# A change to a kernel

A Trainium2 kernel in Tile. Each change is traced through the code before it is run; then its result is given, and at the end why.

## The inputs

From the reference program:

~~~python
kernel_name = 'mk_decoder_postln_d2_seqx_r4_39d455'
~~~

The reference program's inputs, by name, type and shape:

~~~text
x: float32 [8, 256, 256]
ctx_768: float32 [8, 77, 192]
L0_attn_W_in: float32 [1024, 256]
L0_attn_conv_w: float32 [512, 4]
L0_attn_conv_b: float32 [512]
L0_attn_W_xproj: float32 [544, 512]
L0_attn_D: float32 [512]
L0_attn_W_out: float32 [256, 512]
L0_xattn_Wq: float32 [256, 1024]
L0_xattn_Wk: float32 [192, 1024]
L0_xattn_Wv: float32 [192, 1024]
L0_xattn_Wo: float32 [1024, 256]
L0_xattn_bo: float32 [256]
L0_ffn_w12: float32 [8, 512, 256]
L0_ffn_w3: float32 [8, 256, 256]
L0_ffn_shared_w1: float32 [1024, 256]
L0_ffn_shared_w2: float32 [1024, 256]
L0_ffn_shared_w3: float32 [256, 1024]
L0_ffn_router_w: float32 [8, 256]
L0_ffn_expert_bias: float32 [8]
L1_attn_w_qkv: float32 [768, 256]
L1_attn_w_out: float32 [256, 256]
L1_attn_b_out: float32 [256]
L1_xattn_Wq: float32 [256, 1024]
L1_xattn_Wk: float32 [192, 1024]
L1_xattn_Wv: float32 [192, 1024]
L1_xattn_Wo: float32 [1024, 256]
L1_xattn_bo: float32 [256]
L1_ffn_g_info: float32 [12, 2, 256]
L1_ffn_W_qkv: float32 [256, 768]
L1_ffn_W_proj: float32 [256, 256]
L1_ffn_b_proj: float32 [256]
~~~

## The kernel

This version passes the check below. Parts that the changes do not touch are left out, as marked.

~~~python
from contextlib import ExitStack
import numpy as np
import concourse.bass as bass
import concourse.tile as tile
from concourse import bass_isa, mybir
from concourse._compat import with_exitstack
from concourse.masks import make_identity
F32 = mybir.dt.float32
U32 = mybir.dt.uint32
I32 = mybir.dt.int32
AF = mybir.ActivationFunctionType
ALU = mybir.AluOpType
AX = mybir.AxisListType
PSUM = bass.MemoryType.PSUM
P = 128
NB, SEQ, D = 8, 256, 256
NT = NB * SEQ
NBLK = NT // P
NCTX, DCTX = 77, 192
EPS = 1e-5
BIG = 1e30
REG = 5
NXB = 39
WEX = 1536
_CONST = {}
# ... lines 26 to 31 left out
NCONST = _at
def pool_of(tc, **kw):
    if kw.get("space") != bass.MemoryType.DRAM:
        kw["reuse_waits"] = "tile"
    return tc.tile_pool(**kw)
@with_exitstack
def decoder_kernel(ctx: ExitStack, tc: tile.TileContext, a: dict, out: bass.AP):
# ... lines 39 to 44 left out
    ident = const.tile([P, P], F32, name="ident")
    make_identity(nc, ident)
    ones = const.tile([P, P], F32, name="ones")
    nc.gpsimd.memset(ones, 1.0)
    nhalf = const.tile([P, 256], F32, name="nhalf")
    nc.gpsimd.memset(nhalf, -0.5)
    n_evac = [0]
    def evac(dst, src):
        n_evac[0] += 1
        if n_evac[0] % 2:
            nc.scalar.copy(dst, src)
        else:
            nc.vector.tensor_copy(dst, src)
    def bank(pool, tag):
        return pool.tile([P, 512], F32, tag=tag, name=f"ps_{tag}")
    def bcast(t, axis, shape):
        return t.unsqueeze(axis).to_broadcast(shape)
    def transposed(tr, x_b, xT_s, half):
        for kc in range(2):
            for j in range(2):
                nc.tensor.transpose(
                    tr[:, kc * 256 + j * P : kc * 256 + (j + 1) * P],
                    x_b[:, j, kc * P : (kc + 1) * P],
                    ident,
                )
        nc.scalar.copy(
            xT_s[:, :, half * 256 : (half + 1) * 256], tr.rearrange("p (k t) -> p k t", k=2)
        )
    def norm(o_ps, x_b, dst):
        r = lnp.tile([P, 2, D], F32, tag="r", name="r")
        nc.vector.tensor_tensor(r, o_ps.rearrange("p (j d) -> p j d", j=2), x_b, ALU.add)
        normed(r, dst)
    def normed(r, dst):
        st = lnp.tile([P, 2, 6], F32, tag="st", name="st")
        mv = lnp.tile([P, 2, 2], F32, tag="mv", name="mv")
# ... lines 80 to 82 left out
        rstd = lnp.tile([P, 2], F32, tag="rstd", name="rstd")
# ... lines 84 to 90 left out
    def with_bias(x_b, bias):
        xb = lnp.tile([P, 2, D], F32, tag="xb", name="xb")
        nc.gpsimd.tensor_tensor(xb, x_b, bcast(bias, 1, [P, 2, D]), ALU.add)
        return xb
    def new_x():
        return (
            xpool.tile([P, 4, D], F32, tag="x", name="x_s"),
            xpool.tile([P, 2, 512], F32, tag="xT", name="xT_s"),
        )
    def weight(pool, src, k, n, p=P):
        t = pool.tile([P, 2048], F32, tag="w", name="w")
        v = t[:p, : k * n].rearrange("p (k n) -> p k n", k=k)
        nc.sync.dma_start(out=v, in_=src.rearrange("(k p) n -> p k n", p=p))
        return v
    def mamba(xs, W, cv):
        w_in, w_bc, w_dt, w_out = W
        with pool_of(tc, name="m1", bufs=1) as m1, pool_of(
            tc, name="m2", bufs=2
        ) as m2, pool_of(tc, name="mps", bufs=2, space=PSUM) as mps:
            done, xc, sz, y = [], {}, {}, {}
            def one():
                return mps.tile([P, 512], F32, tag="one", name="one")
            def pair():
                return mps.tile([P, 2, 512], F32, tag="pair", name="pair", bufs=3)
            def turn_in(s):
                x_s, xT_s = xs[s]
                for half in range(2):
                    transposed(one(), x_s[:, half * 2 : half * 2 + 2, :], xT_s, half)
            def project(s):
                xT_s = xs[s][1]
                xc[s], sz[s] = [], []
                for c2 in range(4):
                    ps = pair()
                    for i in range(2):
                        c = c2 * 2 + i
# ... lines 126 to 130 left out
                    if c2 >= 2:
                        z = m2.tile([P, 2, 512], F32, tag="sz", name="sz", bufs=4)
                        nc.scalar.activation(z, ps, AF.Silu)
                        sz[s].append(z)
                        continue
                    xp = m2.tile([P, 4, SEQ + 3], F32, tag="xp", name="xp")
                    nc.gpsimd.memset(xp[:, :, 0:3], 0.0)
                    nc.scalar.copy(xp[:, :, 3:], ps.rearrange("p i (b t) -> p (i b) t", b=2))
                    acc = m2.tile([P, 4, SEQ], F32, tag="acc", name="acc")
# ... lines 140 to 150 left out
                    t = m2.tile([P, 2, 512], F32, tag="xc", name="xc", bufs=4)
                    nc.scalar.activation(
                        t, acc.rearrange("p (i b) t -> p i (b t)", i=2), AF.Silu
                    )
                    xc[s].append(t)
            def state(s):
                ps = one()
                for c in range(4):
                    nc.tensor.matmul(
                        ps[:32, :], w_bc[:, c, :], xc[s][c // 2][:, c % 2, :],
                        start=c == 0, stop=c == 3,
                    )
                sh = m1.tile([32, 512], F32, tag="sh", name="sh")
                nc.vector.stream_shuffle(sh, ps[:32, :], [(i + 16) % 32 for i in range(32)])
                bc_p = m1.tile([32, 512], F32, tag="bc_p", name="bc_p")
                nc.vector.tensor_tensor(bc_p, ps[:32, :], sh, ALU.mult)
                return bc_p
            def state_sums(bc_p):
                ps = one()
                nc.tensor.matmul(ps, ones[:16, :], bc_p[:16, :], start=True, stop=True)
                bc = m1.tile([P, 512], F32, tag="bc", name="bc")
                nc.scalar.copy(bc, ps)
                return bc
            def steps(s, c2):
                ps = pair()
                for i in range(2):
                    c = c2 * 2 + i
# ... lines 178 to 182 left out
                e = m2.tile([P, 2, 512], F32, tag="e", name="e")
# ... lines 184 to 186 left out
            def gated(s, c2, ps, e, bc):
                nc.scalar.activation(e, e, AF.Ln, bias=1.0)
                t = m2.tile([P, 2, 512], F32, tag="y", name="y", bufs=3)
                nc.vector.scalar_tensor_tensor(t, ps, 0.0, e, ALU.max, ALU.add)
                nc.gpsimd.tensor_tensor(t, t, bcast(bc, 1, [P, 2, 512]), ALU.mult)
                for i in range(2):
                    c = c2 * 2 + i
                    nc.vector.scalar_tensor_tensor(
                        t[:, i], t[:, i], cv[:, c, 5:6], xc[s][c2][:, i], ALU.add, ALU.mult
                    )
                nc.gpsimd.tensor_tensor(t, t, sz[s][c2], ALU.mult)
                y.setdefault(s, []).append(t)
            def outputs(s, half):
                if half == 0:
                    done.append(new_x())
                n_s = done[s][0]
                o = one()
# ... lines 204 to 212 left out
            def turn_out(s, half, ps):
                n_s, nT_s = done[s]
                transposed(ps, n_s[:, half * 2 : half * 2 + 2, :], nT_s, half)
# ... lines 216 to 232 left out
        return done, [
            lambda ps, half=half: turn_out(3, half, ps) for half in range(2)
        ]
    def cross(xs, W, bias, ctxT, at_unit, after, tail):
        wv, wo, wk, wqT = W
        H8 = 8 * NCTX
        NCH = 5
        LAST = H8 - 4 * P
        NU = 2 * NB
        with ExitStack() as st:
            c1 = st.enter_context(pool_of(tc, name="c1", bufs=1))
            cps = st.enter_context(pool_of(tc, name="cps", bufs=2, space=PSUM))
            dram = st.enter_context(pool_of(tc, name="cd", bufs=1, space=bass.MemoryType.DRAM))
            ud = [dram.tile([16, NCTX, D], F32, name=f"ud{b}") for b in range(NB)]
            KTs, Ms, ps_u, pTs, os_, Us = {}, {}, {}, {}, {}, {}
            done = []
            def mm():
                return cps.tile([P, 512], F32, tag="mm", name="mm")
            def pair():
                return cps.tile([P, 2, 512], F32, tag="sc", name="sc", bufs=3)
            def x_of(b):
                s, half = divmod(b, 2)
                return (xs[s][0][:, half * 2 : half * 2 + 2, :],
                        xs[s][1][:, :, half * 256 : (half + 1) * 256])
            def weighted_values(g, c0):
                VT = c0.tile([P, 4, NB * NCTX], F32, tag="VT", name="VT")
                for i in range(4):
                    ps, hp = pair(), g * 4 + i
                    for q in range(2):
                        for kc in range(2):
                            nc.tensor.matmul(
                                ps[:, q, : 4 * NCTX], wv[:, kc, hp * P : (hp + 1) * P],
                                ctxT[:, kc, q * 4 * NCTX : (q + 1) * 4 * NCTX],
                                start=kc == 0, stop=kc == 1,
                            )
                    evac(
                        VT[:, i].rearrange("p (q n) -> p q n", q=2), ps[:, :, : 4 * NCTX]
                    )
                for c in range(NCH):
                    lo, hi = c * P, min((c + 1) * P, NB * NCTX)
                    m = hi - lo
                    U = c0.tile([P, 8, D], F32, tag="U", name="U", bufs=2)
                    for i2 in range(2):
                        ps = pair()
                        for i in range(2):
                            for k in range(2):
                                hp = g * 4 + i2 * 2 + i
                                nc.tensor.matmul(
                                    ps[:m, k, i * D : (i + 1) * D],
                                    VT[k * 64 : (k + 1) * 64, i2 * 2 + i, lo:hi],
                                    wo[k * 64 : (k + 1) * 64, hp, :],
                                    start=True, stop=True, tile_position=(k * 64, 0),
                                )
                        evac(
                            U[:m, i2 * 4 : i2 * 4 + 4].rearrange("p (i k) d -> p k i d", k=2),
                            ps[:m].rearrange("p k (i d) -> p k i d", i=2),
                        )
                    for b in range(lo // NCTX, (hi - 1) // NCTX + 1):
                        n0, n1 = max(lo - b * NCTX, 0), min(hi - b * NCTX, NCTX)
                        r = b * NCTX - lo
                        nc.sync.dma_start(
                            out=ud[b][g * 8 : (g + 1) * 8, n0:n1].rearrange("h n d -> n h d"),
                            in_=U[r + n0 : r + n1],
                        )
            def load_U(b):
                U = Us[b] = c2.tile([P, 2, NCH, D], F32, tag="Ub", name="Ub")
                rows = ud[b].rearrange("h n d -> (h n) d")
                for g in range(2):
                    nc.sync.dma_start(
                        out=U[:, g, 0:4],
                        in_=rows[g * H8 : g * H8 + 4 * P].rearrange("(c p) d -> p c d", p=P),
                    )
                    nc.sync.dma_start(
                        out=U[:LAST, g, 4], in_=rows[g * H8 + 4 * P : (g + 1) * H8]
                    )
            def keys(q, part):
                if part == 0:
                    KTs[q] = c1.tile([P, 8, 2 * NCTX], F32, tag="KT", name="KT")
                ps = pair()
                for i in range(4):
                    hp = part * 4 + i
                    for kc in range(2):
                        nc.tensor.matmul(
                            ps[:, i // 2, i % 2 * 2 * NCTX : (i % 2 + 1) * 2 * NCTX],
                            wk[:, kc, hp * P : (hp + 1) * P],
                            ctxT[:, kc, q * 2 * NCTX : (q + 1) * 2 * NCTX],
                            start=kc == 0, stop=kc == 1,
                        )
                nc.scalar.activation(
                    KTs[q][:, part * 4 : part * 4 + 4].rearrange("p (a i) n -> p a (i n)", a=2),
                    ps[:, :, : 4 * NCTX], AF.Copy, scale=0.125,
                )
            def weighted_keys(q, g):
                M = Ms[q, g] = c1.tile([P, 8, 2, 2 * NCTX], F32, tag="M", name="M", bufs=3)
                for i in range(4):
                    ps, hp = pair(), g * 4 + i
                    for kc in range(2):
                        for k in range(2):
                            nc.tensor.matmul(
                                ps[:, k, kc * 2 * NCTX : (kc + 1) * 2 * NCTX],
                                wqT[k * 64 : (k + 1) * 64, hp, kc * P : (kc + 1) * P],
                                KTs[q][k * 64 : (k + 1) * 64, hp, :],
                                start=True, stop=True, tile_position=(k * 64, 0),
                            )
                    nc.scalar.copy(
                        M[:, i * 2 : i * 2 + 2].rearrange("p k c n -> p k (c n)"),
                        ps[:, :, : 4 * NCTX],
                    )
            def scores(u):
                b, g = divmod(u, 2)
                M, xT_b = Ms[b // 2, g], x_of(b)[1]
                at = b % 2 * NCTX
                for j in range(2):
                    sc = pair()
                    for kc in range(2):
                        for a in range(2):
                            nc.tensor.matmul(
                                sc[:, a, : 4 * NCTX], xT_b[:, kc, j * P : (j + 1) * P],
                                M[:, a * 4 : a * 4 + 4, kc, at : at + NCTX],
                                start=kc == 0, stop=kc == 1,
                            )
                    sv = sc[:, :, : 4 * NCTX].rearrange("p a (i n) -> p a i n", i=4)
                    nmx = c2.tile([P, 2, 4], F32, tag="nmx", name="nmx", bufs=3)
                    nc.vector.tensor_reduce(nmx, sv, AX.X, ALU.max, negate=True)
                    p = pbuf[(2 * u + j) % 4]
                    nc.vector.tensor_tensor(
                        p[:, :H8].rearrange("p (a i n) -> p a i n", a=2, i=4), sv,
                        bcast(nmx, 3, [P, 2, 4, NCTX]), ALU.add,
                    )
                    nc.scalar.activation(p[:, :H8], p[:, :H8], AF.Exp)
                    pv = p[:, :H8].rearrange("p (h n) -> p h n", h=8)
                    sm = c2.tile([P, 8], F32, tag="sm", name="sm", bufs=3)
                    nc.vector.tensor_reduce(sm, pv, AX.X, ALU.add)
                    nc.vector.reciprocal(sm, sm)
                    nc.gpsimd.tensor_tensor(pv, pv, bcast(sm, 2, [P, 8, NCTX]), ALU.mult)
                    ps_u[u, j] = p
            def turn(u):
                pT = pTs[u] = c2.tile([P, NCH, SEQ], F32, tag="pT", name="pT")
                for j in range(2):
                    p = ps_u.pop((u, j))
                    tr = pair().rearrange("p a t -> p (a t)")
                    for c in range(NCH):
                        nc.tensor.transpose(
                            tr[:, c * P : (c + 1) * P], p[:, c * P : (c + 1) * P], ident
                        )
                    evac(
                        pT[:, :, j * P : (j + 1) * P],
                        tr[:, : NCH * P].rearrange("p (c t) -> p c t", c=NCH),
                    )
            def outputs(u):
                b, g = divmod(u, 2)
                if g == 0:
                    os_[b] = mm()
                o, pT = os_[b], pTs.pop(u)
                for j in range(2):
                    for c in range(NCH):
                        n = P if c < 4 else LAST
                        nc.tensor.matmul(
                            o[:, j * D : (j + 1) * D], pT[:n, c, j * P : (j + 1) * P],
                            Us[b][:n, g, c], start=g == 0 and j == 0 and c == 0,
                            stop=g == 1 and j == 1 and c == NCH - 1,
                        )
                if g == 0:
                    return
                s, half = divmod(b, 2)
                if half == 0:
                    done.append(new_x())
                xb = with_bias(x_of(b)[0], bias)
                norm(os_.pop(b), xb, done[s][0][:, half * 2 : half * 2 + 2, :])
            def turn_x(b, ps):
                s, half = divmod(b, 2)
                n_s, nT_s = done[s]
                transposed(ps, n_s[:, half * 2 : half * 2 + 2, :], nT_s, half)
            with pool_of(tc, name="c0", bufs=1) as c0:
                for g in range(2):
                    weighted_values(g, c0)
                    for piece in tail[g : g + 1]:
                        piece(mm())
            for piece in tail[2:]:
                piece(mm())
            c2 = st.enter_context(pool_of(tc, name="c2", bufs=2))
            pbuf = []
            for i in range(4):
                p = c2.tile([P, NCH * P], F32, name=f"p{i}", bufs=1)
                nc.gpsimd.memset(p[:, H8:], 0.0)
                pbuf.append(p)
            keys(0, 0)
            keys(0, 1)
            weighted_keys(0, 0)
            load_U(0)
            for u in range(-1, NU + 1):
# ... lines 424 to 430 left out
                if 0 <= u and q + 1 < NB // 2:
                    if k < 2:
                        keys(q + 1, k)
                    else:
                        weighted_keys(q + 1, k - 2)
                b, odd = divmod(u, 2)
                if odd and 0 <= b < NB - 1:
                    load_U(b + 1)
                if odd and 0 <= b - 1:
                    turn_x(b - 1, mm())
                if not odd and 0 <= b - 2:
                    after(b - 2, *done[(b - 2) // 2], mm())
                if 0 <= u < NU:
                    turn(u)
                at_unit(u)
        return done, [
            lambda ps: turn_x(NB - 1, ps),
            lambda ps: after(NB - 1, *done[-1], ps),
        ]
    class Route:
        def __init__(self, st, rw, ebias, cs):
            self.rw, self.ebias, self.cs = rw, ebias, cs
            self.r1 = r1 = st.enter_context(pool_of(tc, name="rt1", bufs=1))
            self.r2 = st.enter_context(pool_of(tc, name="rt2", bufs=1))
            self.dram = st.enter_context(
                pool_of(tc, name="rtd", bufs=1, space=bass.MemoryType.DRAM)
            )
            self.xd = self.dram.tile([NT, D], F32, name="xd")
            self.mask = r1.tile([P, NBLK, 8], F32, name="mask")
            self.gates = r1.tile([P, NBLK, 8], F32, name="gates")
            self.within = r1.tile([P, NBLK, 8], F32, name="within")
            self.cum = r1.tile([P, NBLK + 1, 8], F32, name="cum")
            nc.vector.memset(self.cum[:, 0, :], 0.0)
            self.g = r1.tile([P, 2, NBLK], F32, name="g")
            self.slot = r1.tile([P, 2, NBLK], U32, name="slot")
            self.token = r1.tile([P, NXB], U32, name="token")
            self.expert = r1.tile([P, NXB], I32, name="expert")
        def add(self, s, n_s, xT_s, ps):
            r2 = self.r2
            at = slice(s * 4, s * 4 + 4)
            nc.sync.dma_start(
                out=self.xd[s * 512 : (s + 1) * 512].rearrange("(j p) d -> p j d", p=P), in_=n_s
            )
# ... lines 474 to 479 left out
            sg = r2.tile([P, 4, 8], F32, tag="sg", name="sg")
            nc.scalar.activation(sg, ps[:, :32].rearrange("p (j e) -> p j e", j=4), AF.Sigmoid)
            sb = r2.tile([P, 4, 8], F32, tag="sb", name="sb")
# ... lines 483 to 485 left out
            gt = r2.tile(full, F32, tag="gt", name="gt")
            eq = r2.tile(full, F32, tag="eq", name="eq")
# ... lines 488 to 492 left out
            rank = r2.tile([P, 4, 8], F32, tag="rank", name="rank")
# ... lines 494 to 497 left out
        def count(self, s, ps):
            at = slice(s * 4, s * 4 + 4)
            m32 = self.mask[:, at].rearrange("p j e -> p (j e)")
            nc.tensor.matmul(ps[:, 64:96], self.cs["upper"], m32, start=True, stop=True)
            nc.tensor.matmul(ps[:, 96:128], ones, m32, start=True, stop=True)
            nc.scalar.copy(self.within[:, at], ps[:, 64:96].rearrange("p (j e) -> p j e", j=4))
            for j in range(4):
                k = s * 4 + j
                nc.vector.tensor_tensor(
                    self.cum[:, k + 1], self.cum[:, k], ps[:, 96 + j * 8 : 104 + j * 8], ALU.add
                )
        def finish(self, ps):
            r2, cs = self.r2, self.cs
            full = [P, NBLK, 8]
            cmp = r2.tile([P, 8, NBLK], F32, name="cmp")
# ... lines 513 to 516 left out
            nb = r2.tile([P, 3, 8], F32, name="nb")
            nc.vector.tensor_reduce(nb[:, 0], cmp, AX.X, ALU.add)
            b8 = r2.tile([P, 8, 8], F32, name="b8")
# ... lines 520 to 526 left out
            pos = r2.tile(full, F32, name="pos")
# ... lines 528 to 530 left out
            sl = r2.tile([P, 2, NBLK], F32, name="sl")
            nc.vector.tensor_reduce(sl[:, 1], pos, AX.X, ALU.max)
            nc.vector.tensor_reduce(sl[:, 0], pos, AX.X, ALU.add)
            nc.vector.tensor_tensor(sl[:, 0], sl[:, 0], sl[:, 1], ALU.subtract)
            nc.vector.tensor_copy(self.slot, sl)
            bi = r2.tile([P, 2, 2, NBLK], U32, name="bi")
            nc.vector.tensor_scalar(bi[:, 0], self.slot, 7, None, ALU.logical_shift_right)
            nc.vector.tensor_scalar(bi[:, 1], self.slot, 127, None, ALU.bitwise_and)
            bf = r2.tile([P, 2, 2, NBLK], F32, name="bf")
            nc.vector.tensor_copy(bf, bi)
            n = 0
            for k in range(2):
                wide = [P, NBLK, NXB]
                v = r2.tile(wide, F32, tag="v", name="v")
# ... lines 545 to 549 left out
                for q in range(4):
                    wide = [P, 4, P]
                    oh = r2.tile(wide, F32, tag="oh", name="oh", bufs=2)
# ... lines 553 to 564 left out
            ce = r2.tile(wide, F32, name="ce")
# ... lines 566 to 568 left out
            ex = r2.tile([P, NXB], F32, name="ex")
            nc.vector.tensor_reduce(ex, ce, AX.X, ALU.add)
            nc.vector.tensor_scalar(ex, ex, 7.0, float(WEX), ALU.min, ALU.mult)
            nc.vector.tensor_copy(self.expert, ex)
            hi = r2.tile(full, F32, name="hi")
            nc.vector.tensor_tensor(hi, pos, bcast(sl[:, 1], 2, full), ALU.is_equal)
            nc.vector.tensor_tensor(hi, hi, self.gates, ALU.mult)
            nc.vector.tensor_reduce(self.g[:, 1], hi, AX.X, ALU.add)
            nc.vector.tensor_tensor(hi, self.gates, hi, ALU.subtract)
            nc.vector.tensor_reduce(self.g[:, 0], hi, AX.X, ALU.add)
    def experts(xs, W, route, tail):
        w1, w2, w3 = W
        with pool_of(tc, name="e1", bufs=1) as e1, pool_of(
            tc, name="e2", bufs=2
        ) as e2, pool_of(tc, name="eps", bufs=2, space=PSUM) as eps:
            wE = e1.tile([P, 8 * WEX], F32, name="wE")
            for i in range(4):
                cols = slice(i * 2 * WEX, (i + 1) * 2 * WEX)
                nc.sync.dma_start(out=wE[:, cols], in_=a["wE"][:, cols])
            yd = route.dram.tile([NXB * P, D], F32, name="yd")
            done = []
            def mm():
                return eps.tile([P, 512], F32, tag="mm", name="mm", bufs=5)
            def tr():
                return eps.tile([P, 512], F32, tag="tr", name="tr", bufs=3)
            def shared(s, tail=()):
                x_s, xT_s = xs[s]
                hs = []
                for c in range(8):
                    if c == 3:
                        for piece in tail:
                            piece(tr())
                    cols = slice(c * P, (c + 1) * P)
                    ps1, ps2 = mm(), mm()
                    for ps, w in ((ps1, w1), (ps2, w2)):
                        for kc in range(2):
# ... lines 605 to 607 left out
                    g = e2.tile([P, 512], F32, tag="g", name="g")
                    nc.scalar.activation(g, ps1, AF.Silu)
                    h = e2.tile([P, 512], F32, tag="h", name="h", bufs=9)
                    last = nc.vector.tensor_tensor(h, g, ps2, ALU.mult)
                    hs.append(h)
                n_s, nT_s = new_x()
                done.append((n_s, nT_s))
# ... lines 615 to 629 left out
            def column(j, at, n):
                return wE[:, bass.ds(offs[j] + at, n)]
            offs, xbs, xTs, hs, hTs = {}, {}, {}, {}, {}
            def gather(j):
                xb = xbs[j] = e2.tile([P, D], F32, tag="xb", name="xb", bufs=6)
                nc.gpsimd.indirect_dma_start(
                    xb, None, route.xd, bass.IndirectOffsetOnAxis(route.token[:, j : j + 1], 0)
                )
            def turned(src, tag, to_scalar):
                t = tr()
                for k in range(2):
                    nc.tensor.transpose(
                        t[:, k * P : (k + 1) * P], src[:, k * P : (k + 1) * P], ident
                    )
                dst = e2.tile([P, 2, P], F32, tag=tag, name=tag, bufs=3)
                v = t[:, :256].rearrange("p (k t) -> p k t", k=2)
                nc.scalar.copy(dst, v) if to_scalar else nc.vector.tensor_copy(dst, v)
                return dst
            def turn_in(j):
                xTs[j] = turned(xbs.pop(j), "xbT", True)
            def hidden(j):
# ... lines 651 to 660 left out
                g = e2.tile([P, 256], F32, tag="gb", name="gb")
                nc.scalar.activation(g, ps[:, :256], AF.Silu)
                h = hs[j] = e2.tile([P, 256], F32, tag="hb", name="hb")
                nc.vector.tensor_tensor(h, g, ps[:, 256:], ALU.mult)
            def turn_hidden(j):
                hTs[j] = turned(hs.pop(j), "hT", False)
            def results(j):
                hT, y_ps = hTs.pop(j), tr()
                for hc in range(2):
                    nc.tensor.matmul(
                        y_ps[:, :D], hT[:, hc, :], column(j, 1024 + hc * D, D),
                        start=hc == 0, stop=hc == 1,
                    )
                y = e2.tile([P, D], F32, tag="y", name="y", bufs=3)
                evac(y, y_ps[:, :D])
                nc.sync.dma_start(out=yd[j * P : (j + 1) * P], in_=y)
            def fetch(s):
                ys = []
                for i in range(4):
                    for k in range(2):
                        y = e2.tile([P, D], F32, tag="yg", name="yg", bufs=16)
# ... lines 682 to 689 left out
            def combine(s, ys, after, turn=True):
                n_s, nT_s = done[s]
                for half in range(2):
                    r = lnp.tile([P, 2, D], F32, tag="r", name="r")
# ... lines 694 to 705 left out
            def turn_out(s, half, ps):
                n_s, nT_s = done[s]
                transposed(ps, n_s[:, half * 2 : half * 2 + 2, :], nT_s, half)
# ... lines 709 to 738 left out
    class Heads16:
        def __init__(self, st, sel, queries, keys):
            self.queries, self.keys = queries, keys
            c1 = st.enter_context(pool_of(tc, name="h1", bufs=1))
            self.c2 = st.enter_context(pool_of(tc, name="h2", bufs=2))
            self.ps = st.enter_context(pool_of(tc, name="hps", bufs=1, space=PSUM))
            self.sel = sel
            self.vals = []
            for i in range(2):
                va = c1.tile([P, 2, 16, 64], F32, name=f"va{i}")
                nc.gpsimd.memset(va, 0.0)
                self.vals.append(va)
            self.nmx, self.sums, self.p, self.pT, self.op, self.rT, self.oT = ({} for _ in range(7))
        def mm(self):
            return self.ps.tile([P, 512], F32, tag="mm", name="ps_mm", bufs=1)
        def pair(self):
            return self.ps.tile([P, 2, 512], F32, tag="sc", name="ps_sc", bufs=3)
        def project(self, w, col, xT_b):
            ps = self.pair()[:, 0, :]
            for c in range(2):
                for kc in range(2):
                    nc.tensor.matmul(
                        ps[:, c * SEQ : (c + 1) * SEQ],
                        w[:, kc, col + c * P : col + (c + 1) * P], xT_b[:, kc, :],
                        start=kc == 0, stop=kc == 1,
                    )
            return ps.rearrange("p (c t) -> p c t", c=2)
        def values(self, b, xT_b, wv, keep=False):
            ps = self.mm()
            for kb in range(2):
                for kc in range(2):
                    nc.tensor.matmul(
                        ps[:, kb * D : (kb + 1) * D], xT_b[:, kc, kb * P : (kb + 1) * P],
                        wv[:, kc, :], start=kc == 0, stop=kc == 1,
                    )
            vn = self.c2.tile([P, 2, D], F32, tag="vn", name="vn")
            nc.scalar.copy(vn, ps.rearrange("p (k d) -> p k d", k=2))
            va = self.vals[b % 2].rearrange("p k (g n) x -> p (k g) n x", n=4)
            v = vn.rearrange("p k (g n d) -> p (k g) n d", n=4, d=16)
            for n in range(4):
                nc.gpsimd.tensor_copy(va[:, :, n, n * 16 : (n + 1) * 16], v[:, :, n])
            return vn
        def scores(self, i):
            b, g = divmod(i, 4)
            c, u = divmod(g, 2)
            if g == 0:
                self.nmx[b] = self.c2.tile([P, 2, 16], F32, tag="nmx", name="nmx")
                self.sums[b] = self.c2.tile([P, 2, 16], F32, tag="sums", name="sums")
            for qb in range(2):
# ... lines 788 to 798 left out
                p = self.p[i, qb] = self.c2.tile([P, 4, SEQ], F32, tag="p", name="p", bufs=4)
# ... lines 800 to 805 left out
        def turn(self, i):
            pT = self.pT[i] = self.c2.tile([P, 4, 2, SEQ], F32, tag="pT", name="pT")
# ... lines 808 to 820 left out
        def products(self, i):
# ... lines 822 to 824 left out
            if g == 0:
                self.op[b] = self.ps.tile([P, 2, SEQ], F32, tag="op", name="op", bufs=1)
# ... lines 827 to 836 left out
        def turn_sums(self, b):
            rs = self.sums.pop(b)
            nc.vector.reciprocal(rs, rs)
            tr = self.mm()
            for qb in range(2):
                nc.tensor.transpose(tr[:16, qb * P : (qb + 1) * P], rs[:, qb, :], ident)
            rT = self.rT[b] = self.c2.tile([16, SEQ], F32, tag="rT", name="rT", bufs=1)
            nc.scalar.copy(rT, tr[:16, :SEQ])
        def spread_sums(self, b):
            rT = self.rT.pop(b)
            ps = self.mm()
            for c in range(2):
                nc.tensor.matmul(
                    ps[:, c * SEQ : (c + 1) * SEQ], self.sel[:, c, :], rT, start=True, stop=True
                )
            rb = self.rT[b] = self.c2.tile([P, 2, SEQ], F32, tag="rb", name="rb", bufs=1)
            nc.scalar.copy(rb, ps.rearrange("p (c t) -> p c t", c=2))
        def normed(self, b):
            oT = self.oT[b] = self.c2.tile([P, 2, SEQ], F32, tag="oT", name="oT", bufs=1)
            nc.vector.tensor_tensor(oT, self.op.pop(b), self.rT.pop(b), ALU.mult)
            return oT
        def out(self, oT, w):
            o = self.mm()
            for j in range(2):
                for c in range(2):
                    nc.tensor.matmul(
                        o[:, j * D : (j + 1) * D], oT[:, c, j * P : (j + 1) * P], w[:, c, :],
                        start=c == 0, stop=c == 1,
                    )
            return o
        def run(self, between):
            n = 4 * NB
            for i in range(n + 4):
                if i < n:
                    self.scores(i)
                if 0 <= i - 2 < n:
                    self.products(i - 2)
                between(*divmod(i, 4))
                if 0 <= i - 1 < n:
                    self.turn(i - 1)
    def rotary(xs, W, bias, cs, sel16, tail):
        wqk, wv, wo = W
        done = []
        swap = [i // 16 * 16 + (i + 8) % 16 for i in range(32)]
        with ExitStack() as st:
            r1 = st.enter_context(pool_of(tc, name="r1", bufs=1))
            rot = r1.tile([P, 2, 2, SEQ], F32, name="rot")
            nc.sync.dma_start(out=rot, in_=a["rot"].rearrange("p (i k t) -> p i k t", i=2, k=2))
            qrs = [r1.tile([P, 2, SEQ], F32, name=f"qr{i}") for i in range(2)]
            kps = [r1.tile([P, 4, 2, SEQ], F32, name=f"kp{i}") for i in range(2)]
            def queries(b, c, u, r, qb):
                return qrs[b % 2][r * 64 : (r + 1) * 64, c, qb * P : (qb + 1) * P]
            def keys(b, c, u, r):
                return kps[b % 2][r * 64 : (r + 1) * 64, 2 * u : 2 * u + 2, c, :]
            at = Heads16(st, sel16, queries, keys)
            def xT_of(b):
                return xs[b // 2][1][:, :, b % 2 * 256 : (b % 2 + 1) * 256]
            def project(b, i):
                ps = at.project(wqk, i * 256, xT_of(b))
                x = at.c2.tile([P, 2, SEQ], F32, tag="qk", name="qk")
                nc.scalar.copy(x, ps)
                sw = at.c2.tile([P, 2, SEQ], F32, tag="sw", name="sw")
# ... lines 899 to 938 left out
            def turn_out(b, ps):
                s, half = divmod(b, 2)
                transposed(ps, done[s][0][:, half * 2 : half * 2 + 2, :], done[s][1], half)
# ... lines 942 to 946 left out
    class Signs:
        def __init__(self, st, wq, g_row, cs):
# ... lines 949 to 951 left out
            gn = s1.tile([P, 16, 16], F32, name="gn")
            gsq = s1.tile([P, 16, 16], F32, name="gsq")
            gss = s1.tile([P, 16], F32, name="gss")
# ... lines 955 to 960 left out
            self.sim = s1.tile([P, NBLK], F32, name="sim")
        def add(self, b, xT_s, ps):
# ... lines 963 to 970 left out
            pr = self.s2.tile([P, 2, D], F32, tag="pr", name="pr")
            nc.vector.tensor_tensor(pr, pv, bcast(self.gnf, 1, [P, 2, D]), ALU.mult)
            sq = self.s2.tile([P, 2, D], F32, tag="sq", name="sq")
            nc.scalar.activation(sq, pv, AF.Square)
            dot = self.s2.tile([P, 2, 16], F32, tag="dot", name="dot")
            ssq = self.s2.tile([P, 2, 16], F32, tag="ssq", name="ssq")
# ... lines 977 to 985 left out
        def positive(self):
            s1, cs, sim = self.s1, self.cs, self.sim
            nc.vector.tensor_scalar_mul(sim, sim, 1.0 / 16.0)
            ext = s1.tile([P, 2, NBLK], F32, name="ext")
# ... lines 990 to 992 left out
            e2 = s1.tile([P, 2], F32, name="e2")
            nc.vector.tensor_reduce(e2, ext, AX.X, ALU.max)
            e3 = s1.tile([P, 2], F32, name="e3")
            nc.gpsimd.partition_all_reduce(e3, e2, P, bass_isa.ReduceOp.max)
            rng = s1.tile([P, 1], F32, name="rng")
            nc.vector.tensor_tensor(rng, e3[:, 0:1], e3[:, 1:2], ALU.add)
            nc.vector.reciprocal(rng, rng)
            pos = s1.tile([P, NBLK], F32, name="pos")
# ... lines 1001 to 1004 left out
    def split(xs, W, bias, signs, cs, sel16, tail):
        wqkv, wo = W
        wv = wqkv[:, :, 512:768]
        with ExitStack() as st:
            s1 = st.enter_context(pool_of(tc, name="s3", bufs=1))
            pads = []
            for i in range(2):
                pad = s1.tile([P, 2, 3, 2, SEQ], F32, name=f"pad{i}")
                nc.gpsimd.memset(pad, 0.0)
                pads.append(pad)
            def queries(b, c, u, r, qb):
                return pads[b % 2][r * 64 : (r + 1) * 64, u, 0, c, qb * P : (qb + 1) * P]
            def keys(b, c, u, r):
                return pads[b % 2][r * 64 : (r + 1) * 64, u, 1:3, c, :]
            at = Heads16(st, sel16, queries, keys)
            sgT = s1.tile([4 * NB, SEQ], F32, name="sgT")
            dram = st.enter_context(pool_of(tc, name="sd", bufs=1, space=bass.MemoryType.DRAM))
            sgd = dram.tile([4 * NB, SEQ], F32, name="sgd")
            sgr = sgd.rearrange("(k b) t -> k b t", k=4)
            qks, vns, orrs, mnegs, rg = {}, {}, {}, {}, {}
            def xT_of(b):
                return xs[b // 2][1][:, :, b % 2 * 256 : (b % 2 + 1) * 256]
            def project(b, i):
                ps = at.project(wqkv, i * 256, xT_of(b))
                if i == 0:
                    qks[b] = at.c2.tile([P, 2, 2, SEQ], F32, tag="qk", name="qk")
# ... lines 1031 to 1041 left out
            def mask(b):
# ... lines 1043 to 1055 left out
                mneg = mnegs[b] = at.c2.tile([P, SEQ], F32, tag="mneg", name="mneg")
                nc.sync.dma_start(out=mneg, in_=sgr[3, b].partition_broadcast(P))
            def registers_scores(b):
                qk = qks.pop(b)
                sc = at.mm()
                for c in range(2):
                    qd = at.c2.tile([P, 8, 8], F32, tag="qd", name="qd")
# ... lines 1063 to 1070 left out
                sl = rg[b] = at.c2.tile([P, SEQ], F32, tag="nsl", name="nsl")
                nc.vector.tensor_tensor(sl, sc[:, :SEQ], mnegs.pop(b), ALU.add)
                nmx = at.c2.tile([P, 1], F32, tag="nnmx", name="nnmx")
                nc.vector.tensor_reduce(nmx, sl, AX.X, ALU.max, negate=True)
                sm = at.c2.tile([P, 1], F32, tag="nsm", name="nsm")
# ... lines 1076 to 1078 left out
            def registers_turn(b):
                sl = rg.pop(b)
                tr = at.mm()
                for kb in range(2):
                    nc.tensor.transpose(
                        tr[:, kb * P : (kb + 1) * P], sl[:, kb * P : (kb + 1) * P], ident
                    )
                pn = rg[b] = at.c2.tile([P, 2, P], F32, tag="pn", name="pn")
                nc.scalar.copy(pn, tr[:, :256].rearrange("p (k t) -> p k t", k=2))
            def registers_products(b):
# ... lines 1089 to 1096 left out
                od = at.c2.tile([P, 2, 8, 8], F32, tag="od", name="od")
# ... lines 1098 to 1103 left out
                orr = orrs[b] = at.c2.tile([P, 2, 8], F32, tag="orr", name="orr")
# ... lines 1105 to 1107 left out
            def between(b, k):
# ... lines 1109 to 1128 left out
                if k == 2:
                    if b > 0:
# ... lines 1131 to 1133 left out
                        y = at.c2.tile([P, 2, D], F32, tag="y", name="y")
# ... lines 1135 to 1150 left out
            sg = s1.tile([P, 2, 4, NB], F32, name="sg")
# ... lines 1152 to 1169 left out
    def load_x(s):
        x_s, xT_s = new_x()
        for half in range(2):
            nc.sync.dma_start(
                out=x_s[:, half * 2 : half * 2 + 2, :], in_=x_rows[s * 2 + half]
            )
        xs.append((x_s, xT_s))
    def cross_weights(pool, i, other=None):
        return (
            weight(pool, a[f"Wv{i}"], 2, 1024, 96), weight(pool, a[f"Wo{i}"], 8, D),
            weight(pool, a[f"Wk{i}"], 2, 1024, 96), weight(other or pool, a[f"Wq{i}T"], 8, D),
        )
    with ExitStack() as st:
        wx = st.enter_context(pool_of(tc, name="wx", bufs=3))
        cv = const.tile([P, 4, 6], F32, name="cv")
        w_bc = const.tile([P, 4, 32], F32, name="w_bc")
        ctxT = const.tile([96, 2, NB * NCTX], F32, name="ctxT")
        cst = const.tile([P, NCONST], F32, name="cst")
        cs = {n: cst[:, lo:hi] for n, (lo, hi) in _CONST.items()}
        rw = const.tile([P, 2, 8], F32, name="rw")
        rows = {
            n: const.tile([P, a[n].shape[0]], F32, name=f"row_{n}")
# ... lines 1192 to 1194 left out
        with pool_of(tc, name="wq", bufs=1) as wq:
# ... lines 1196 to 1211 left out
            def shared_weights(u):
                for at, n, k, w in ((4, "sw1T", 2, 1024), (8, "sw2T", 2, 1024), (14, "sw3T", 8, D)):
                    if u == at:
                        W3.append(weight(wx, a[n], k, w))
            def routed(b, n_s, nT_s, ps):
                if b % 2:
                    route.add(b // 2, n_s, nT_s, ps)
                    if b < NB - 1:
                        route.count(b // 2, ps)
            xs, tail = cross(xs, W2, rows["bo0"], ctxT, shared_weights, routed, tail)
        xs, tail = experts(xs, W3, route, tail)
    with pool_of(tc, name="wc", bufs=1) as wc, ExitStack() as st:
        sel16 = wc.tile([16, 2, P], F32, name="sel16")
        nc.sync.dma_start(out=sel16, in_=a["sel16"].rearrange("k (c m) -> k c m", c=2))
        w6 = wc.tile([P, 2048], F32, name="w6")
        W6 = []
        for n, lo, hi in (("W_qkv", 0, 1536), ("W_proj", 1536, 2048)):
# ... lines 1229 to 1232 left out
        with pool_of(tc, name="wb", bufs=5) as wb:
            W4 = []
            w4 = wb.tile([P, 2048], F32, tag="w", name="w")
# ... lines 1236 to 1249 left out
    def put(name, v):
        lo, hi = _CONST[name]
        c[:, lo:hi] = v
# ... lines 1253 to 1276 left out
    def c(v):
        return np.ascontiguousarray(v)
# ... lines 1279 to 1316 left out
def _program(arrays):
    import concourse.bacc as bacc
    nc = bacc.Bacc("TRN2", target_bir_lowering=False, num_devices=1)
    a = {
        n: nc.dram_tensor(f"in_{n}", v.shape, mybir.dt.from_np(v.dtype), kind="ExternalInput").ap()
        for n, v in arrays.items()
    }
    out = nc.dram_tensor("out_0", (NB, SEQ, D), F32, kind="ExternalOutput").ap()
    with tile.TileContext(nc) as tc:
        decoder_kernel(tc, a, out)
    return nc
def kernel(**inputs):
    from concourse.bass_utils import run_bass_kernel_spmd
    arrays = _arrays(inputs)
    nc = _program(arrays)
    r = run_bass_kernel_spmd(nc, [{f"in_{n}": v for n, v in arrays.items()}], core_ids=[0])
    return r.results[0]["out_0"]
~~~

## The check

Each version is built for the chip and then run in the instruction-level simulator with its race detector on. The run must end, and the outputs must be finite and agree with the reference within bounds. A version can fail by a data race, a semaphore race, a deadlock, NaN or inf, wrong values, a read of memory that it has not written, or a refusal by the build. The simulator fills memory that was never written with NaN and refuses most reads of bytes that still belong to an earlier tile. Tile gives a tile its slot at its first write; tiles of one tag take their slots in the order in which the code first writes them, while other ready work may be reordered; a deadlock over slots is found when the kernel is built.

## Change 1, to the kernel above

~~~diff
--- before.py
+++ after.py
@@ -244,7 +244,7 @@
             cps = st.enter_context(pool_of(tc, name="cps", bufs=2, space=PSUM))
             dram = st.enter_context(pool_of(tc, name="cd", bufs=1, space=bass.MemoryType.DRAM))
             ud = [dram.tile([16, NCTX, D], F32, name=f"ud{b}") for b in range(NB)]
-            KTs, Ms, ps_u, pTs, os_, Us = {}, {}, {}, {}, {}, {}
+            KTs, VTs, Ms, ps_u, pTs, os_, Us = ({} for _ in range(7))
             done = []
             def mm():
                 return cps.tile([P, 512], F32, tag="mm", name="mm")
@@ -254,46 +254,50 @@
                 s, half = divmod(b, 2)
                 return (xs[s][0][:, half * 2 : half * 2 + 2, :],
                         xs[s][1][:, :, half * 256 : (half + 1) * 256])
-            def weighted_values(g, c0):
-                VT = c0.tile([P, 4, NB * NCTX], F32, tag="VT", name="VT")
+            def span(c):
+                return c * P, min((c + 1) * P, NB * NCTX)
+            def values(c, g):
+                lo, hi = span(c)
+                if g == 0:
+                    VTs[c] = c1.tile([P, 8, P], F32, tag="VT", name="VT")
+                ps = mm()
                 for i in range(4):
-                    ps, hp = pair(), g * 4 + i
-                    for q in range(2):
-                        for kc in range(2):
+                    hp = g * 4 + i
+                    for kc in range(2):
+                        nc.tensor.matmul(
+                            ps[:, i * P : i * P + hi - lo], wv[:, kc, hp * P : (hp + 1) * P],
+                            ctxT[:, kc, lo:hi], start=kc == 0, stop=kc == 1,
+                        )
+                evac(
+                    VTs[c][:, g * 4 : g * 4 + 4, : hi - lo],
+                    ps.rearrange("p (i n) -> p i n", i=4)[:, :, : hi - lo],
+                )
+            def weighted_values(c, g):
+                lo, hi = span(c)
+                m, VT = hi - lo, VTs[c]
+                U = c1.tile([P, 8, D], F32, tag="U", name="U", bufs=2)
+                for i2 in range(2):
+                    ps = pair()
+                    for i in range(2):
+                        for k in range(2):
+                            hp = g * 4 + i2 * 2 + i
                             nc.tensor.matmul(
-                                ps[:, q, : 4 * NCTX], wv[:, kc, hp * P : (hp + 1) * P],
-                                ctxT[:, kc, q * 4 * NCTX : (q + 1) * 4 * NCTX],
-                                start=kc == 0, stop=kc == 1,
+                                ps[:m, k, i * D : (i + 1) * D],
+                                VT[k * 64 : (k + 1) * 64, hp, :m],
+                                wo[k * 64 : (k + 1) * 64, hp, :],
+                                start=True, stop=True, tile_position=(k * 64, 0),
                             )
                     evac(
-                        VT[:, i].rearrange("p (q n) -> p q n", q=2), ps[:, :, : 4 * NCTX]
-                    )
-                for c in range(NCH):
-                    lo, hi = c * P, min((c + 1) * P, NB * NCTX)
-                    m = hi - lo
-                    U = c0.tile([P, 8, D], F32, tag="U", name="U", bufs=2)
-                    for i2 in range(2):
-                        ps = pair()
-                        for i in range(2):
-                            for k in range(2):
-                                hp = g * 4 + i2 * 2 + i
-                                nc.tensor.matmul(
-                                    ps[:m, k, i * D : (i + 1) * D],
-                                    VT[k * 64 : (k + 1) * 64, i2 * 2 + i, lo:hi],
-                                    wo[k * 64 : (k + 1) * 64, hp, :],
-                                    start=True, stop=True, tile_position=(k * 64, 0),
-                                )
-                        evac(
-                            U[:m, i2 * 4 : i2 * 4 + 4].rearrange("p (i k) d -> p k i d", k=2),
-                            ps[:m].rearrange("p k (i d) -> p k i d", i=2),
-                        )
-                    for b in range(lo // NCTX, (hi - 1) // NCTX + 1):
-                        n0, n1 = max(lo - b * NCTX, 0), min(hi - b * NCTX, NCTX)
-                        r = b * NCTX - lo
-                        nc.sync.dma_start(
-                            out=ud[b][g * 8 : (g + 1) * 8, n0:n1].rearrange("h n d -> n h d"),
-                            in_=U[r + n0 : r + n1],
-                        )
+                        U[:m, i2 * 4 : i2 * 4 + 4].rearrange("p (i k) d -> p k i d", k=2),
+                        ps[:m].rearrange("p k (i d) -> p k i d", i=2),
+                    )
+                for b in range(lo // NCTX, (hi - 1) // NCTX + 1):
+                    n0, n1 = max(lo - b * NCTX, 0), min(hi - b * NCTX, NCTX)
+                    r = b * NCTX - lo
+                    nc.sync.dma_start(
+                        out=ud[b][g * 8 : (g + 1) * 8, n0:n1].rearrange("h n d -> n h d"),
+                        in_=U[r + n0 : r + n1],
+                    )
             def load_U(b):
                 U = Us[b] = c2.tile([P, 2, NCH, D], F32, tag="Ub", name="Ub")
                 rows = ud[b].rearrange("h n d -> (h n) d")
@@ -323,7 +327,7 @@
                     ps[:, :, : 4 * NCTX], AF.Copy, scale=0.125,
                 )
             def weighted_keys(q, g):
-                M = Ms[q, g] = c1.tile([P, 8, 2, 2 * NCTX], F32, tag="M", name="M", bufs=3)
+                M = Ms[q, g] = c1.tile([P, 8, 2, 2 * NCTX], F32, tag="M", name="M", bufs=2)
                 for i in range(4):
                     ps, hp = pair(), g * 4 + i
                     for kc in range(2):
@@ -403,19 +407,25 @@
                 s, half = divmod(b, 2)
                 n_s, nT_s = done[s]
                 transposed(ps, n_s[:, half * 2 : half * 2 + 2, :], nT_s, half)
-            with pool_of(tc, name="c0", bufs=1) as c0:
-                for g in range(2):
-                    weighted_values(g, c0)
-                    for piece in tail[g : g + 1]:
-                        piece(mm())
-            for piece in tail[2:]:
-                piece(mm())
             c2 = st.enter_context(pool_of(tc, name="c2", bufs=2))
             pbuf = []
             for i in range(4):
                 p = c2.tile([P, NCH * P], F32, name=f"p{i}", bufs=1)
                 nc.gpsimd.memset(p[:, H8:], 0.0)
                 pbuf.append(p)
+            more = {}
+            for c in range(NCH):
+                for k in range(4):
+                    u = (-2, -2, 1, 5, 8)[c] + k if c != 1 else -1 + k // 2
+                    more.setdefault(u if c else -2, []).append(
+                        lambda c=c, k=k: (values, weighted_values)[k // 2](c, k % 2)
+                    )
+            for i, piece in enumerate(more[-2]):
+                piece()
+                for t in tail[i : i + 1]:
+                    t(mm())
+            for t in tail[4:]:
+                t(mm())
             keys(0, 0)
             keys(0, 1)
             weighted_keys(0, 0)
@@ -433,6 +443,8 @@
                         keys(q + 1, k)
                     else:
                         weighted_keys(q + 1, k - 2)
+                for piece in more.get(u, ()):
+                    piece()
                 b, odd = divmod(u, 2)
                 if odd and 0 <= b < NB - 1:
                     load_U(b + 1)
~~~

### Trace

1. The hunks, in order.
 - Dictionaries: `VTs` is added.
 - `weighted_values(g, c0)` becomes `span(c)`, `values(c, g)` (PSUM tag "mm", SBUF tag "VT" in `c1`, one slot) and `weighted_values(c, g)` (PSUM tag "sc", SBUF tag "U" in `c1`, two slots, DMA to `ud[b]`).
 - `M` goes from `bufs=3` to `bufs=2`.
 - The `c0` pool and its loop are removed. `c2` and `pbuf` move earlier, a schedule `more` is built, its -2 entries run before `keys(0, 0)`, and the `tail` pieces are interleaved.
 - In the unit loop, `more.get(u)` runs after the keys and before `load_U(b + 1)`.

2. `values` operands. The `lhsT` is `wv[:, kc, hp * P : ...]` on 96 partitions, and the `rhs` is `ctxT[:, kc, lo:hi]`, also 96 partitions. Four groups of two matmuls fill columns i*128 onward of one 2 KiB bank. Does a later `start` spoil an earlier group? The Trainium skill's PSUM page says `first_mm` clears bits and not data. Each group finishes its `kc` pair before the next begins, so finished data stays. Chunk 4 has lo=512, hi=616, width 104, and both sides of the evac slice to 104. This closes.

3. `weighted_values` operands. `VT[k * 64 : (k + 1) * 64, hp, :m]` holds head pairs (`hp`) 0..7 for this chunk. For g=1, hp runs 4..7, written by `values(c, 1)`. The PSUM layout and row tiles match the old code: k=0 and k=1 go to separate banks of the pair, so different row tiles do not share a bank. Closed by `ps[:m, k, ...]`.

4. The schedule, by hand. The conditional covers the whole sum, so:
 - c=0: forced to -2, all four pieces, in order k=0,1,2,3.
 - c=1: `-1 + k // 2` gives -1, -1, 0, 0.
 - c=2: units 1, 2, 3, 4.
 - c=3: units 5, 6, 7, 8.
 - c=4: units 8, 9, 10, 11.

 Piece k means `values(c,0)`, `values(c,1)`, `weighted_values(c,0)`, `weighted_values(c,1)`.

5. One VT slot: does a later chunk's VT overtake an earlier one's last read? Only unit 8 is tight. The list there is appended in c order, so `weighted_values(3, 1)` comes before `values(4, 0)`. The last read of VT 3 is therefore traced before the first write of VT 4, and the slot wait points backwards. No cycle arises.

6. Two M slots: `M[q+1, 0]` is made at k==2 and `M[q+1, 1]` at k==3. The lines giving q, k and the place of `scores` (424 to 430) are left out. The loop starts at -1, which suits scores running one unit ahead, but that is not shown. Nothing printed makes two slots fail.

7. Weights. `shared_weights` loads into `wx` (`bufs=3`) at units 4, 8 and 14, while `wv` is now read until unit 9 and `wo` until unit 11. Can the unit 4 load wait on a slot whose last reader stands behind it for ever? The DMA of `sw1T` needs the release of an earlier "w" tile. The readers, `values(4, 1)` and `weighted_values(4, 1)`, do not use `sw1T`. The later `load_U` transfers carry other tags and are ready work that may go ahead of it. No dependency cycle is in the printed lines, though the sync queue is the place where one would have arisen.

8. Does each `load_U(b)` come after every write of `ud[b]`? Batch b holds context rows 77b..77b+76, and chunks are 128 rows wide. `load_U(b + 1)` runs at odd u=2b+1, after that unit's pieces.
 - `load_U(0)`, before the loop: rows 0..76, chunk 0, complete.
 - u=1, batch 1: rows 77..153, chunks 0 and 1. Chunk 1 ended at unit 0. Complete.
 - u=3, batch 2: rows 154..230, chunk 1. Complete.
 - u=5, batch 3: rows 231..307, chunks 1 and 2. Chunk 2 ended at unit 4. Complete.
 - u=7, batch 4: rows 308..384. Chunk 2 ends at row 383, so row 384 belongs to chunk 3.

9. Batch 4 in detail. In `weighted_values(3, g)`, lo=384, and `lo // NCTX` is 4, so b=4 is included with n0=76, n1=77 and r=-76. It writes `ud[4][g*8:(g+1)*8, 76:77]` from `U[0:1]`. For g=0 this is at unit 7, before `load_U(4)`. For g=1 it is at unit 8, after it. `load_U(4)` with g=1 reads `rows[616:1128]` and `rows[1128:1232]`, which is every n of heads 8..15, n=76 included. Those eight rows of 256 floats have no earlier writer: chunk 2 gives batch 4 only n=0..75, and each `ud[b]` is its own tile written once. Does Tile cover this? The later write is ordered after the read as write-after-read, so there is no race, but the read stays ahead of the only writer.

10. The remaining batches. u=9, batch 5: rows 385..461, chunk 3, ended at unit 8. u=11, batch 6: rows 462..538, chunks 3 and 4; chunk 4's last piece is at unit 11 before the load. u=13, batch 7: rows 539..615, complete. Only batch 4 fails.

11. Space. `c1` gains VT 8*128*4 = 4096 bytes and U 16384, and loses one M of 9856, a net 10624 bytes beside `c2`. The total cannot be formed from the printed lines. The `mm` tag gains short-lived users beside the held `os_[b]`; one other slot remains for them to turn over in, as `turn_x` and `after` use it.

12. Weighing. The read in step 9 happens on every schedule, since the dependence is fixed by trace order. The slot questions of steps 6, 7 and 11 are only possible faults. The forecast is a read of DRAM bytes that were never written, NaN by the simulator's fill, which would also spread through the `outputs` matmuls of batch 4 if it were not refused at the read.

Verdict before the run: it reads memory that it has not written, or goes out of bounds (chance of passing: 4 in 100).

### Result

The version produced NaN or inf.

~~~text
NonfiniteError: ud4_857 has 1536 nan elements, 1.171875%
~~~

## Trying a fix

Step 9 found it. `ud4_857` is `ud[4]`; 1536 elements at 1.171875% mean a read of 131072, the 512 rows `rows[616:1128]`. Rows 692, 769, 846, 923, 1000 and 1077 give 6 * 256 = 1536. Chunk 3 must end by unit 7, so its start becomes 4.

~~~diff
--- before.py
+++ after.py
@@ -417,5 +417,5 @@
             for c in range(NCH):
                 for k in range(4):
-                    u = (-2, -2, 1, 5, 8)[c] + k if c != 1 else -1 + k // 2
+                    u = (-2, -2, 1, 4, 8)[c] + k if c != 1 else -1 + k // 2
                     more.setdefault(u if c else -2, []).append(
                         lambda c=c, k=k: (values, weighted_values)[k // 2](c, k % 2)
~~~

Chunk 3 now occupies units 4 to 7, and the pieces of unit 7 precede `load_U(4)`. At unit 4, `weighted_values(2, 1)` is appended before `values(3, 0)`, so the single VT slot still turns over in order. No tile grows, and the failing version already got past the build. The remaining risk is a fault later in the run, such as the weight slots or a race that the NaN hid. Chance of passing: 88 in 100.

The patched version passed the check.

The run confirms that starting chunk 3 at unit 4 cures the fault in the simulator; the patched version was not run on a chip. The rest of the change stays. The shared unit moves with chunk 3: unit 4 now carries the last piece of chunk 2 and the first of chunk 3, while unit 8 is no longer shared. Moving only `weighted_values(3, 1)` to unit 7 would be another place to mend, untested here.

## Why change 1 failed

The deciding rule is Tile's, not a line of the kernel: Tile orders a read only after writes traced before it, so a writer traced later cannot feed it. Before the change, the `c0` loop traced every write of `ud` ahead of `load_U(0)`, which protected all the batches.

On a chip (not run) the transfer would also read these rows before their only write and feed whatever DRAM held into batch 4's `outputs`, so this is real harm.

The trace in hindsight. Step 9 decided it, finding that the rows "have no earlier writer". The result came as NaN elements, while step 12 led with "a read of DRAM bytes that were never written" and gave NaN as its form; the cause is the same.

Steps 6, 7 and 11 rested partly on left-out lines. The patched version keeps two M slots, the `wx` loads and the new tiles, so its pass settles those doubts for build and simulator. It meets the VT handover of step 5 at unit 4 instead of unit 8, again with the last read traced first.

To carry over. When producer work is spread over loop units, list for each consumer the last producer piece it reads, boundary rows included, and check that this piece is traced before the read: here one row of batch 4 lay in the next chunk.
